# A change to a kernel

A Trainium2 kernel in raw Bass. Each change is traced through the code before it is run; then its result is given, and at the end why.

## The inputs

From the reference program:

~~~python
kernel_name = 'mk_macaron_d1_jaxref_r8_cac156'
_drawn_inputs = setup_inputs
def setup_inputs(seed: int=0):
    np.random.seed(seed)
    _w = jnp.asarray
    def _L0_attn_setup():
        import jax, jax.numpy as jnp
        import numpy as np
        B, M, D, H, K, V = (4, 256, 128, 16, 64, 64)
        key = jax.random.key(seed)
        ks = jax.random.split(key, 5)
        return {'x': jax.random.normal(ks[0], (B, M, D), dtype=jnp.float32), 'P_q': jax.random.normal(ks[1], (H, D, K), dtype=jnp.float32) * 0.02, 'P_k': jax.random.normal(ks[2], (H, D, K), dtype=jnp.float32) * 0.02, 'P_v': jax.random.normal(ks[3], (H, D, V), dtype=jnp.float32) * 0.02, 'P_o': jax.random.normal(ks[4], (H, D, V), dtype=jnp.float32) * 0.02}
    _L0_attn_in = _L0_attn_setup()
    def _L0_ffn_setup():
        import jax, jax.numpy as jnp
        import numpy as np
        B, S, H = (2, 256, 128)
        E, F, K = (64, 64, 8)
        G, TG = (8, 4)
        SCALE = 2.5
        F_SH = 64
        def _gate(x, gate_w, gate_bias):
            scores = jax.nn.sigmoid(x @ gate_w.T)
            sc = scores + gate_bias[None, :]
            T = x.shape[0]
            group_scores = jax.lax.top_k(sc.reshape(T, G, E // G), 2)[0].sum(-1)
            _, gidx = jax.lax.top_k(group_scores, TG)
            gmask = jnp.zeros((T, G), sc.dtype).at[jnp.arange(T)[:, None], gidx].set(1.0)
            smask = jnp.repeat(gmask, E // G, axis=1)
            masked = jnp.where(smask > 0, sc, -jnp.inf)
            _, tidx = jax.lax.top_k(masked, K)
            tw = jnp.take_along_axis(scores, tidx, axis=1)
            tw = tw / (tw.sum(-1, keepdims=True) + 1e-20)
            return (tidx, tw * SCALE)
        key = jax.random.key(seed)
        ks = jax.random.split(key, 9)
        def w(k, shape, fan_in):
            return jax.random.normal(k, shape, jnp.float32) / np.float32(np.sqrt(fan_in))
        return {'hidden_states': jax.random.normal(ks[0], (B, S, H), jnp.float32), 'gate_w': w(ks[1], (E, H), H), 'gate_bias': jax.random.normal(ks[2], (E,), jnp.float32) * 0.01, 'We_gate': w(ks[3], (E, H, F), H), 'We_up': w(ks[4], (E, H, F), H), 'We_down': w(ks[5], (E, F, H), F), 'Ws_gate': w(ks[6], (H, F_SH), H), 'Ws_up': w(ks[7], (H, F_SH), H), 'Ws_down': w(ks[8], (F_SH, H), F_SH)}
    _L0_ffn_in = _L0_ffn_setup()
    _d = {'L0_attn_x': _L0_attn_in['x'], 'L0_attn_P_q': _L0_attn_in['P_q'], 'L0_attn_P_k': _L0_attn_in['P_k'], 'L0_attn_P_v': _L0_attn_in['P_v'], 'L0_attn_P_o': _L0_attn_in['P_o'], 'L0_ffn_gate_w': _L0_ffn_in['gate_w'], 'L0_ffn_gate_bias': _L0_ffn_in['gate_bias'], 'L0_ffn_We_gate': _L0_ffn_in['We_gate'], 'L0_ffn_We_up': _L0_ffn_in['We_up'], 'L0_ffn_We_down': _L0_ffn_in['We_down'], 'L0_ffn_Ws_gate': _L0_ffn_in['Ws_gate'], 'L0_ffn_Ws_up': _L0_ffn_in['Ws_up'], 'L0_ffn_Ws_down': _L0_ffn_in['Ws_down']}
    _x0 = _d['L0_attn_x']
    _d['L0_attn_x'] = jax.random.normal(jax.random.fold_in(jax.random.key(seed), 1), (16, 256, 128), dtype=_x0.dtype)
    del _x0
    return _d
def setup_inputs(seed=0):
    import zlib
    import numpy as np
    out = dict(_drawn_inputs(seed))
    spreads = {}
    factors = {'L0_attn_P_q': 6.67, 'L0_attn_P_k': 8.0}
    for name, (base, spread) in spreads.items():
        noise = np.random.default_rng([zlib.crc32(name.encode()), seed]).standard_normal(out[name].shape)
        drawn = base * np.exp(spread * noise) if base else spread * noise
        out[name] = jnp.asarray(drawn.astype(out[name].dtype))
    for name, factor in factors.items():
        out[name] = (out[name] * factor).astype(out[name].dtype)
    return out
~~~

## The kernel

This version passes the check below. Parts that the changes do not touch are left out, as marked.

~~~python
from contextlib import ExitStack
from dataclasses import dataclass
import concourse.bass as bass
from concourse import mybir
F32 = mybir.dt.float32
F32R = mybir.dt.float32r
BF16 = mybir.dt.bfloat16
I32 = mybir.dt.int32
ALU = mybir.AluOpType
# ... lines 10 to 16 stand in the diff
F = 64
NG = 8
TOPK = 8
TOPK_GROUPS = 4
PAIRS = E // 2
SLOTS = PAIRS + 1
H = 16
HD = 64
SEQ = 256
CT = 4
CHUNK = CT * P
# ... lines 28 to 37 left out
LEAD_A = 3
SPARSE = 4
DENSE = 4
TILES = (TOPK * SPARSE * CHUNK - E) // P + E
QUADS_R = -(-TILES // CT)
ROWS = QUADS_R * CHUNK
# ... lines 44 to 54 stand in the diff
@dataclass(frozen=True)
class Route:
    n: int
    front: int
    chunk: int
# ... lines 60 to 67 left out
FIRST = routes_of([(0, True), (1, True), (4, False), (5, False), (6, False), (7, False), (2, True), (3, True)])
SECOND = routes_of([(0, False), (1, False), (2, False), (3, False), (4, True), (5, True), (6, True), (7, True)],
# ... lines 70 to 78 left out
def persistent_buffers(ctx, nc):
    def sb(name, shape, dt=F32):
        return ctx.enter_context(nc.sbuf_tensor("r_" + name, shape, dt))
# ... lines 82 to 90 left out
    b.top8 = sb("top8", [P, CT, TOPK])
# ... lines 92 to 96 left out
    b.val, b.ptop = sb("val", [P, SPARSE, CT * E]), sb("ptop", [P, SPARSE, CT, TOPK])
    b.eqt = sb("eqt", [P, TOPK, E])
    b.idx = sb("idx", [P, 2, SPARSE * CT, TOPK], I32)
    b.w8 = sb("w8", [P, 2, SPARSE * CT, TOPK])
    b.wsum, b.winv = sb("wsum", [P, CT]), sb("winv", [P, CT])
    b.cnt_i, b.cnt_p = sb("cnt_i", [P, E], I32), sb("cnt_p", [P, E], I32)
    b.scan = sb("scan", [P, 2, PAD + E])
# ... lines 104 to 110 stand in the diff
    def space(pool):
        if done[0] >= 1:
            pool.wait_ge(spare_cleared, done[0])
        nc.gpsimd.memset(b.spare[:, :], 0.0).then_inc(spare_cleared, 1)
        done[0] += 1
    return space
def router(ctx, nc, tag, order, w, x_all, b, x_rows, f):
    me = Parts()
    def sem(name):
        return ctx.enter_context(nc.semaphore(tag + name))
# ... lines 121 to 124 left out
    plan_step = sem("plan_step")
    rank_done, rank_read, place_step = sem("rank_done"), sem("rank_read"), sem("place_step")
    weigh_step = sem("weigh_step")
    idx_done, scattered = sem("idx_done"), sem("scattered")
# ... lines 129 to 136 left out
    def on_tensor(pe, misc, take_misc):
# ... lines 138 to 155 left out
        def count():
# ... lines 157 to 164 left out
            nc.tensor.matmul(misc[:, 0:CT * E], w["before"][:, :], b.mask[:, k, :], start=True, stop=False)
# ... lines 166 to 168 left out
    def on_scalar(act, misc):
# ... lines 170 to 176 left out
        def sigmoid(r):
            act.wait_ge(logits_done, r.front + 1)
            if r.dense >= 1:
                before = max(q.n for q in order[:r.n] if q.dense >= 0)
                act.wait_ge(route_step, steps_before(order, before + 1))
# ... lines 182 to 188 left out
    def on_vector(dve, misc):
        tt, V = nc.vector.tensor_tensor, nc.vector
# ... lines 191 to 219 left out
        def clear_run():
            V.memset(b.run[:, 0, 0:E], 0.0).then_inc(run_zero, 1)
# ... lines 222 to 316 left out
        def plan(i):
            scan = b.scan
            if i > 1:
                dve.wait_ge(plan_step, i - 1)
            if i == 0:
                dve.wait_ge(count_done, 1)
                V.tensor_scalar(b.cnt_i[:, :], misc[:, 0:E], float(P - 1), None, ALU.add).then_inc(count_read, 1)
                return
            if i == 1:
                dve.wait_ge(count_read, 1)
                ins = V.tensor_scalar(b.cnt_p[:, :], b.cnt_i[:, :], 7, 7, ALU.logical_shift_right,
                                      ALU.logical_shift_left)
            elif i == 2:
                dve.wait_ge(w["padded"], 1)
                ins = V.tensor_copy(scan[:, 0, PAD:], b.cnt_p[:, :])
            elif i < 9:
                k = 1 << (i - 3)
                src, dst = (i - 3) % 2, (i - 2) % 2
                ins = tt(scan[:, dst, PAD:], scan[:, src, PAD:], scan[:, src, PAD - k:PAD + E - k], ALU.add)
            elif i == 9:
                ins = tt(b.behind[:, :, :], scan[:, 0, PAD:].rearrange("p (a e) -> p a e", a=1).to_broadcast([P, CT, E]),
                         w["tile_no"][:, :].rearrange("p (t a) -> p t a", a=1).to_broadcast([P, CT, E]), ALU.is_le)
            elif i == 10:
# ... lines 340 to 347 stand in the diff
            val, ptop = b.val[:, k, :], b.ptop[:, k]
            if i == 0:
                dve.wait_ge(rank_done, k + 1)
                dve.wait_ge(plan_step, 8)
                V.scalar_tensor_tensor(by_tile(val, E), by_tile(misc[:, 0:CT * E], E), 1.0, start, ALU.add, ALU.add)\
                    .then_inc(rank_read, 1)
            elif i == 1:
                dve.wait_ge(rank_read, k + 1)
                tt(val, val, b.mask[:, k, :], ALU.mult).then_inc(place_step, 1)
            elif i == 2:
                dve.wait_ge(place_step, 2 * k + 1)
                V.memset(b.hold[:, 3:4], 0.0)
                for t in range(CT):
                    ins = V.max(ptop[:, t, :], b.val[:, k, t * E:(t + 1) * E])
                ins.then_inc(place_step, 1)
            elif i == 3:
                dve.wait_ge(place_step, 2 * k + 2)
                V.tensor_scalar(b.idx[:, f, CT * k:CT * (k + 1), :], ptop, -1.0, None, ALU.add).then_inc(idx_done, 1)
# ... lines 366 to 396 left out
    def on_gpsimd(pool):
        veps, moments, rstd = b.veps, b.moments, b.rstd
        def rstd_of(r):
            pool.wait_ge(ln_step, LN_STEPS * r.front + 2)
            nc.gpsimd.tensor_tensor(veps[:, :], moments[:, :, 1], w["eps"][:, 0:CT], ALU.add).then_inc(rstd_step, 1)
            pool.wait_ge(rstd_step, 2 * r.front + 1)
            if r.front >= 1:
                pool.wait_ge(ln_step, LN_STEPS * r.front)
            nc.gpsimd.tensor_tensor(rstd[:, :], veps[:, :], w["minus_half"][:, :], ALU.pow).then_inc(rstd_step, 1)
        def dispatch(i, spaced=True):
            tile, half = divmod(i, 2)
            k, t = divmod(tile, CT)
            if t == 0 and half == 0:
                pool.wait_ge(idx_done, k + 1)
            for j in HALVES[half]:
                nc.gpsimd.indirect_dma_start(
                    x_rows[:, :], bass.IndirectOffsetOnAxis(ap=b.idx[:, f, CT * k + t, j:j + 1], axis=0),
                    b.xk[:, k, t, :], None).then_inc(scattered, 16)
                if spaced:
                    b.space(pool)
        return rstd_of, dispatch
    def on_sync(sp, mix_rows):
# ... lines 419 to 426 left out
    me.route_step, me.mixT_done, me.mix_stored, me.scattered = route_step, mixT_done, mix_stored, scattered
    me.plan_step, me.weigh_step, me.xn_turned = plan_step, weigh_step, xn_turned
    me.on_tensor, me.on_scalar, me.on_vector, me.on_gpsimd, me.on_sync = on_tensor, on_scalar, on_vector, on_gpsimd, on_sync
    return me
def combiner(nc, x_all, b, y_rows, r, f, g_buf, gathered, added):
    TILES_EACH = SPARSE * CT
    times_before = [f * len(range(i, TILES_EACH, GBUFS)) for i in range(GBUFS)]
    added_before = f * TILES_EACH * TOPK
    def on_gpsimd(pool):
        def gather(t, js=range(TOPK), spaced=True):
            if t >= GBUFS and js[0] == 0:
                pool.wait_ge(added, added_before + TOPK * (t - GBUFS + 1))
            for j in js:
                nc.gpsimd.indirect_dma_start(
                    g_buf[:, t % GBUFS, j, :], None, y_rows[:, :],
                    bass.IndirectOffsetOnAxis(ap=b.idx[:, f, t, j:j + 1], axis=0)).then_inc(gathered[t % GBUFS], 16)
                if spaced:
                    b.space(pool)
        return gather
    def on_vector(dve):
        def add(t, js, chunk_of):
            x = x_all[:, chunk_of[t // CT] * CT + t % CT, :]
            for j in js:
                if j == 0:
                    dve.wait_ge(gathered[t % GBUFS], 16 * TOPK * (times_before[t % GBUFS] + t // GBUFS + 1))
                    if t % CT == 0:
                        dve.wait_ge(r.weigh_step, WEIGH_STEPS * (t // CT + 1))
                else:
                    dve.wait_ge(added, added_before + TOPK * t + j)
                nc.vector.scalar_tensor_tensor(x, g_buf[:, t % GBUFS, j, :], b.w8[:, f, t, j:j + 1], x,
                                               ALU.mult, ALU.add).then_inc(added, 1)
        return add
# ... lines 459 to 465 stand in the diff
    C = banks[4]
    ends = banks[8].rearrange("p (s j n d) -> p s j n d", s=2, j=2, n=CT // 2)[:, :, 0]
# ... lines 468 to 474 stand in the diff
        return 0 <= j < QUADS_ALL
    def on_tensor(pe):
        def turn(j):
            if j == 0:
                for s, v in before_banks:
# ... lines 480 to 486 stand in the diff
                src = b.xk[:, j, t, :] if j < SPARSE else q.xq[:, (j - SPARSE) % 3, t, :]
                mm = nc.tensor.transpose(A[j % 2][:, t * P:(t + 1) * P], src, w["ident"][:, :])
            mm.then_inc(turned, 1)
        expert = {}
        def load_experts(j):
            if j < SPARSE:
                expert[j] = [E] * CT
                return
            i = j - SPARSE
            if i == 0:
                pe.wait_ge(r.plan_step, PLAN_STEPS - 1)
            _, expert[j] = nc.values_load_multi_w_load_instructions(
                b.ids[i:i + 1, :], engines=PE_ONLY, min_val=0, max_val=E,
                skip_runtime_bounds_check_because="the number of 64 experts that end at or before a tile")
        def gate_up(j):
            load_experts(j)
            e = expert[j]
# ... lines 504 to 506 left out
            for t in range(CT):
                wt = w["gu"][:, :, e[t], :] if j < SPARSE else \
                    w["gu"][:, :, bass.ds(e[t], 1), :].rearrange("p k a f -> p k (a f)")
# ... lines 510 to 512 left out
        def turn_hid(j):
            pe.wait_ge(hid_done, j + 1)
            if j >= 1:
                pe.wait_ge(hT_copied, j)
            for u in range(2):
                mm = nc.tensor.transpose(C[:, u * P:(u + 1) * P], q.hid[:, j % 2, u * P:(u + 1) * P], w["ident"][:, :])
            mm.then_inc(hid_turned, 1)
        def down(j):
            e = expert.pop(j)
            pe.wait_ge(hT_copied, j + 1)
# ... lines 523 to 528 stand in the diff
                if i < 0:
                    wt = w["wd"][rows, E, :]
                elif side:
                    wt = q.wd_high[rows, i % HIGH_BUFS, n, :]
                else:
                    wt = w["wd"][rows, bass.ds(e[t], 1), :].rearrange("p a h -> p (a h)")
                mm = nc.tensor.matmul(ends[:, side, n, :], q.hidT[rows, j % 2, n, :], wt,
                                      start=True, stop=True)
            mm.then_inc(y_done, 1)
# ... lines 538 to 547 left out
    def on_scalar(act):
# ... lines 549 to 553 left out
        def silu(j):
# ... lines 555 to 557 left out
            nc.scalar.activation(q.sg[:, j % 2, :].rearrange("p (t f) -> p t f", f=F),
                                 B[j % 2].rearrange("p (t n) -> p t n", n=P)[:, :, 0:F], ACT.Silu).then_inc(sg_done, 1)
        def copy_hidT(j):
            act.wait_ge(hid_turned, j + 1)
            if j >= 2:
                act.wait_ge(y_done, j - 1)
            nc.scalar.copy(q.hidT[:, j % 2, :, :], C[:, 0:2 * P].rearrange("p (t n) -> p t n", n=P))\
                .then_inc(hT_copied, 1)
# ... lines 566 to 573 left out
    def on_vector(dve):
        def gated(j):
# ... lines 576 to 578 left out
            nc.vector.tensor_tensor(q.hid[:, j % 2, :].rearrange("p (t f) -> p t f", f=F),
                                    B[j % 2].rearrange("p (t n) -> p t n", n=P)[:, :, F:P],
                                    q.sg[:, j % 2, :].rearrange("p (t f) -> p t f", f=F), ALU.mult).then_inc(hid_done, 1)
        def take_y(j):
            dve.wait_ge(y_done, j + 1)
            if j < SPARSE:
                x = x_all[:, chunk_tiles(chunk_of[j]), :].rearrange("p (n s) d -> p s n d", s=2)
                for side in range(2):
                    ins = nc.vector.scalar_tensor_tensor(x[:, side], ends[:, side], 0.5, x[:, side],
                                                         ALU.mult, ALU.add)
# ... lines 589 to 591 left out
            if i >= YBUFS:
                dve.wait_ge(y_stored[i % YBUFS], 16 * (i // YBUFS))
            nc.vector.tensor_copy(q.yq[:, i % YBUFS, :, :].rearrange("p (n s) d -> p n s d", s=2),
                                  ends.rearrange("p s n d -> p n s d"))\
                .then_inc(y_read, 1)
        def step(j):
            if ok(j - 1):
                gated(j - 1)
# ... lines 600 to 605 stand in the diff
        def load(i):
            if i == 0:
                sp.wait_ge(r.scattered, 16 * TOPK * CT * SPARSE)
# ... lines 609 to 639 stand in the diff
    def sb(name, shape, dt=F32):
        return ctx.enter_context(nc.sbuf_tensor(tag + name, shape, dt))
    q = Parts()
    q.xq, q.xqT = sb("xq", [P, 3, CT, D]), sb("xqT", [P, 2, CHUNK])
    q.wd_high = sb("wd_high", [P, HIGH_BUFS, CT // 2, D])
    q.sg, q.hid = sb("sg", [P, 2, CT * F]), sb("hidq", [P, 2, CT * F])
    q.hidT, q.yq = sb("hidT", [P, 2, CT // 2, P]), sb("yq", [P, YBUFS, CT, D])
    return q
def dense_buffers(ctx, nc, tag, b):
    def sb(name, shape, dt=F32):
        return ctx.enter_context(nc.sbuf_tensor(tag + name, shape, dt))
# ... lines 651 to 656 left out
def dense(ctx, nc, tag, w, x_all, gate_bank, up_bank, acc, misc, d, mix_rows, r, routes, ready=None, split=None, before_banks=()):
    def sem(name):
        return ctx.enter_context(nc.semaphore(tag + name))
    pair_done, chunk_done = sem("pair_done"), sem("chunk_done")
    silu_done, gated, weighted = sem("silu_done"), sem("gated"), sem("weighted")
    yT_done, y_turned, x_updated = sem("yT_done"), sem("y_turned"), sem("x_updated")
# ... lines 663 to 671 left out
    def on_tensor(pe, take_misc):
        def up(g):
# ... lines 674 to 680 left out
            rows = F if p == PAIRS else P
            experts = slice(2 * p, 2 * p + rows // F)
# ... lines 683 to 692 left out
        def down(g):
# ... lines 694 to 700 left out
            rows = F if p == PAIRS else P
            mm = nc.tensor.matmul(acc[:, :], w["wd"][0:rows, 2 * p, :], d.hid[0:rows, g % HIDS, :],
                                  start=(p == 0), stop=(p == PAIRS))
# ... lines 704 to 711 left out
        def slot(g, drain=False):
            ups, downs, _, turn = parts(g, drain)
# ... lines 714 to 720 left out
    def on_scalar(act):
        def silu(g):
            c, p = divmod(g, SLOTS)
            rows = F if p == PAIRS else P
# ... lines 725 to 732 left out
        def slot(g, drain=False):
            ups, _, copy, _ = parts(g, drain)
# ... lines 735 to 739 left out
    def on_vector(dve):
        def gated_product(g):
            rows = F if g % SLOTS == PAIRS else P
            dve.wait_ge(silu_done, g + 1)
            nc.vector.tensor_tensor(d.hid[0:rows, g % HIDS, :], up_bank[g % 3][0:rows, :], d.hid[0:rows, g % HIDS, :],
                                    ALU.mult).then_inc(gated, 1)
        def weighted_product(g):
# ... lines 747 to 755 left out
            nc.vector.tensor_tensor(d.hid[:, g % HIDS, :], d.mix_wide[:, n % 2, p % SPREAD, :], d.hid[:, g % HIDS, :],
                                    ALU.mult).then_inc(weighted, 1)
        def update_x(c):
            dve.wait_ge(y_turned, c + 1)
            t = x_all[:, chunk_tiles(routes[c].chunk), :].rearrange("p t d -> p (t d)")
            nc.vector.tensor_tensor(t, misc[:, :], t, ALU.add).then_inc(x_updated, 1)
        def slot(g, between, drain=False):
            ups, _, _, update = parts(g, drain)
# ... lines 764 to 771 left out
    def on_sync(sp, store_mix):
        def spread(c, n):
# ... lines 774 to 781 left out
            if c == 0 and n == 0:
                at = 1
                for h in range(2):
                    sp.dma_start(d.mix_wide[h * F:(h + 1) * F, 0, 0:1, :],
                                 group[:, h, 0:1, :].to_broadcast([F, 1, CHUNK])).then_inc(first_spread, 16)
            for h in range(2):
                sp.dma_start(d.mix_wide[h * F:(h + 1) * F, n % 2, at:SPREAD, :],
                             group[:, h, at:SPREAD, :].to_broadcast([F, SPREAD - at, CHUNK])).then_inc(mix_spread[n % 2], 16)
        return spread
    p = Parts()
    p.silu_done, p.gated, p.x_updated, p.yT_done, p.weighted = silu_done, gated, x_updated, yT_done, weighted
    p.on_tensor, p.on_scalar, p.on_vector, p.on_sync = on_tensor, on_scalar, on_vector, on_sync
    return p
def row_norm(ctx, nc, w, x_all):
    TB = SEQ // P
    def sb(name, shape, dt=F32):
        return ctx.enter_context(nc.sbuf_tensor("n_" + name, shape, dt))
    def sem(name):
        return ctx.enter_context(nc.semaphore("n_" + name))
# ... lines 801 to 810 left out
    def on_tensor(pe, bank):
# ... lines 812 to 816 left out
    def on_scalar(act, bank):
        def xT_high(n, side):
            act.wait_ge(xn_turned, n + 1)
            nc.scalar.copy(xT_hi[:, side, :], bank[:, 0:SEQ]).then_inc(xT_hi_done, 1)
        return xT_high
    def on_vector(dve, bank):
# ... lines 823 to 845 left out
    def on_gpsimd(pool):
        def rstd_of(n):
            pool.wait_ge(ln_step, LN_STEPS * n + 2)
            nc.gpsimd.tensor_tensor(veps[:, :], moments[:, :, 1], w["eps"][:, 0:veps.shape[1]], ALU.add)\
                .then_inc(rstd_step, 1)
            pool.wait_ge(rstd_step, 2 * n + 1)
            nc.gpsimd.tensor_tensor(rstd[:, :], veps[:, :], w["minus_half"][:, 0:TB], ALU.pow)\
                .then_inc(rstd_step, 1)
        return rstd_of
# ... lines 855 to 857 left out
    parts.on_tensor, parts.on_scalar, parts.on_vector, parts.on_gpsimd = on_tensor, on_scalar, on_vector, on_gpsimd
    return parts
A_ROUTE, A_COUNT, A_PLAN, A_RANK, A_DISPATCH = 14, 44, 45, 48, 49
A_HEAD, A_MIX = 47, 55
GATHER_STEP, ADD_LAG = 3, 4
def attention(nc, w, x_all, banks, psum, rows, b, mix_rows, y_rows, first, second, gathered, added):
# ... lines 864 to 869 left out
    chunk_of = [q.chunk for q in FIRST if q.sparse >= 0]
# ... lines 871 to 877 left out
    with ExitStack() as ctx:
        def sb(name, shape, dt=F32):
            return ctx.enter_context(nc.sbuf_tensor("a_" + name, shape, dt))
        def sem(name):
            return ctx.enter_context(nc.semaphore("a_" + name))
# ... lines 883 to 897 left out
        yT_done, y_turned, x_updated = sem("yT_done"), sem("y_turned"), sem("x_updated")
# ... lines 899 to 903 left out
        second.d = Parts()
        second.d.xn, second.d.score = sb("xn_head", [P, CT, D]), sb("score_head", [P, CT * E])
        second.d.mix, second.d.mixT = sb("mix_head", [P, CT * E]), sb("mixT_head", [P, CHUNK // 2])
# ... lines 907 to 933 left out
        def _(pe):
# ... lines 935 to 937 left out
            _, _, turn_mix, count, rank = second.on_tensor(pe, k_bank, take_k)
# ... lines 939 to 994 left out
            def project_v(c, k):
                s, _ = at(c, k)
# ... lines 997 to 1011 left out
            def score(c, k, pair):
                s, _ = at(c, k)
# ... lines 1014 to 1029 left out
            def turn_prob(c, k, g, live):
                s, _ = at(c, k)
# ... lines 1032 to 1046 left out
            def weigh_values(c, k, live, last):
                s, _ = at(c, k)
# ... lines 1049 to 1061 left out
            def output(c, k, last):
# ... lines 1063 to 1065 left out
                if quad == 0:
                    pe.wait_ge(yT_done, b)
                    if not (isinstance(c, int) and c == 0 and k < LEAD_A):
                        pe.wait_ge(x_updated, b)
# ... lines 1070 to 1111 left out
        def _(act):
            xT_high = rows.on_scalar(act, acc)
            _, _, copy_mixT = second.on_scalar(act, k_bank)
            def front_xT(b_):
# ... lines 1116 to 1118 left out
                nc.scalar.copy(front_xT_of(b_), k_bank[:, 0:SEQ]).then_inc(c_xT, 1)
# ... lines 1120 to 1122 left out
            def exps(c, k):
                s, _ = at(c, k)
# ... lines 1125 to 1138 left out
            def copy_q(c, k):
                s, _ = at(c, k)
# ... lines 1141 to 1145 left out
            def copy_v(c, k):
                s, _ = at(c, k)
# ... lines 1148 to 1152 left out
            def copy_k(c, k):
                s, _ = at(c, k)
# ... lines 1155 to 1159 left out
            def copy_probT(c, k):
                s, _ = at(c, k)
# ... lines 1162 to 1167 left out
            def copy_y(c, k):
                _, b = at(c, k)
                act.wait_ge(out_done, QUADS * b)
                nc.scalar.copy(yT[:, :], acc[:, 0:SEQ]).then_inc(yT_done, 1)
            def slot(c, k, last):
# ... lines 1173 to 1184 left out
                if k % QUADS == 1 and k // QUADS + 1 < NB:
                    if k >= LEAD_A:
                        act.wait_ge(x_updated, at(c, k)[1])
# ... lines 1188 to 1196 left out
        def _(dve):
            ln_moments, ln_apply, xT_low = rows.on_vector(dve, acc)
            _, _, clear_run, route, plan, place, _ = second.on_vector(dve, k_bank)
            add = comb.on_vector(dve)
            V = nc.vector
# ... lines 1202 to 1220 left out
            def front_sigmoid(b_):
                dve.wait_ge(c_exp, b_ + 1)
                V.tensor_scalar(front_score(b_), front_score(b_), 1.0, None, ALU.add).then_inc(c_plus, 1)
                dve.wait_ge(c_plus, b_ + 1)
                done = (c_half, second.score_done)[b_ % 2]
                V.reciprocal(front_score(b_), front_score(b_)).then_inc(done, 1)
# ... lines 1227 to 1245 left out
            def normalise(c, k, pair):
                s, _ = at(c, k)
# ... lines 1248 to 1257 left out
            def copy_o(c, k):
                s, _ = at(c, k)
# ... lines 1260 to 1264 left out
            def maxima(c, k, pair):
                s, _ = at(c, k)
# ... lines 1267 to 1273 left out
                nc.vector.tensor_scalar(bias[:, i, pair, :, :], top[:, i, pair, :, :], -HD ** -0.5, None,
                                        ALU.mult).then_inc(bias_done, 1)
            def update_x(c, k):
                _, b = at(c, k)
                dve.wait_ge(y_turned, b)
                t = x_all[:, row_tiles(b - 1), :].rearrange("p t d -> p (t d)")
                nc.vector.tensor_tensor(t, acc[:, SEQ:2 * SEQ], t, ALU.add).then_inc(x_updated, 1)
# ... lines 1281 to 1311 left out
        def _(pool):
            rstd_of = rows.on_gpsimd(pool)
            _, dispatch = second.on_gpsimd(pool)
            gather = comb.on_gpsimd(pool)
            def front_rstd(b_):
                pool.wait_ge(c_ln, LN_STEPS * b_ + 2)
                nc.gpsimd.tensor_tensor(b.veps[:, 0:TB], b.moments[:, 0:TB, 1], w["eps"][:, 0:TB], ALU.add)\
# ... lines 1319 to 1324 left out
            for k in range(STEPS):
                for i in lists_of(k):
                    gather(i // TOPK, (i % TOPK,), spaced=False)
                if k >= A_DISPATCH:
                    dispatch(k - A_DISPATCH, spaced=False)
                if front_row(k, 6) is not None:
                    front_rstd(front_row(k, 6))
                if moments_row(k) is not None:
                    rstd_of(moments_row(k))
# ... lines 1334 to 1340 stand in the diff
    def taker(self, pe):
        def take(sem, value):
            if self.reader is not None:
                pe.wait_ge(*self.reader)
            self.reader = (sem, value)
# ... lines 1346 to 1353 left out
ROW_AT = 16
def route_steps(at, r, g, per_slot):
    k = per_slot * (g - at - T_ROUTE)
# ... lines 1357 to 1359 left out
        at = g - (PLACE_AT + 1 + PLACE_GAP * k)
        if at == 0:
            yield "place", k, range(PLACE_STEPS)
        at = g - (WEIGH_AT + WEIGH_STEPS * k)
        if 0 <= at < WEIGH_STEPS:
            yield "weigh", k, range(at, at + 1)
def ffn_first(nc, w, x_all, psum, b, mix_rows, x_rows, y_rows, zero, r, rows, x, dr):
# ... lines 1367 to 1369 left out
    chunk_of = [q.chunk for q in sparse_of]
    NS = SLOTS * DENSE
    with ExitStack() as ctx:
        def sem(name):
            return ctx.enter_context(nc.semaphore("f1_" + name))
        with ExitStack() as room:
            d = dense_buffers(room, nc, "f1_", b)
            gw_raw = room.enter_context(nc.sbuf_tensor("f1_gw_raw", [E, D], F32))
            landing = room.enter_context(nc.sbuf_tensor("f1_landing", [P, 3, H * HD], F32))
        q = quad_buffers(ctx, nc, "f1q_")
# ... lines 1380 to 1390 left out
        def load_gate_up(eng, j):
            e = slice(j * GROUP, (j + 1) * GROUP)
            eng.dma_start(w["gu"][:, 0, e, :], dr["wg"][e].rearrange("e d f -> d e f")).then_inc(experts_landed[j], 16)
            eng.dma_start(w["gu"][:, 1, e, :], dr["wu"][e].rearrange("e d f -> d e f")).then_inc(experts_landed[j], 16)
        def ready(pe, p):
            if p == PAIRS:
                pe.wait_ge(shared_landed, 64)
            elif 2 * p % GROUP == 0:
# ... lines 1399 to 1405 stand in the diff
            take_misc = misc_rows.taker(pe)
            turn_xn, logits, turn_mix, count, rank = r.on_tensor(pe, misc, take_misc)
            turn_row = rows.on_tensor(pe, misc)
            slot, quad = dn.on_tensor(pe, take_misc), qd.on_tensor(pe)
            def turn_po(i):
# ... lines 1411 to 1443 left out
            for j in range(QUAD_STEPS):
                quad(j)
                if j == ROW_AT + 4:
                    pe.wait_ge(rows.ln_step, LN_STEPS)
                    turn_row()
        @block.scalar
        def _(act):
# ... lines 1451 to 1496 left out
        def _(dve):
# ... lines 1498 to 1544 left out
        def _(pool):
            rstd_of, dispatch = r.on_gpsimd(pool)
# ... lines 1547 to 1562 left out
            nc.gpsimd.memset(w["before"][:, :], 1.0).then_inc(const_step, 1)
# ... lines 1564 to 1567 left out
            nc.gpsimd.affine_select(out=w["before"][:, :], in_=w["before"][:, :], compare_op=ALU.is_gt, fill=0.0,
# ... lines 1569 to 1574 left out
                                    fill=1.0, base=0, pattern=[[-1, P]], channel_multiplier=1)\
                .then_inc(w["padded"], 1)
            waiting = list(FIRST[1:])
            for i, slot_ in enumerate(SCATTER_AT):
                while waiting and FIRST_AT[waiting[0].n] < slot_:
                    rstd_of(waiting.pop(0))
# ... lines 1581 to 1587 stand in the diff
            spread, quad = dn.on_sync(sp, store_mix), qd.on_sync(sp)
            def load_down(j):
                e = slice(j * GROUP, (j + 1) * GROUP)
                sp.dma_start(w["wd"][0:F, e, :], dr["wd"][e].rearrange("e f h -> f e h")).then_inc(experts_landed[j], 16)
                n = min(GROUP, E - 1 - j * GROUP)
                e = slice(j * GROUP, j * GROUP + n)
                sp.dma_start(w["wd"][F:P, e, :], dr["wd"][e.start + 1:e.stop + 1].rearrange("e f h -> f e h"))\
                    .then_inc(experts_landed[j], 16)
                if n < GROUP:
                    sp.dma_start(w["wd"][F:P, E - 1, :], dr["wd"][0]).then_inc(experts_landed[j], 16)
            def load_tiles(a, b_, landed):
                sp.dma_start(x_all[:, a:b_, :], x[:, a:b_, :]).then_inc(landed, 16)
            def load_shared():
                sp.dma_start(w["gu"][:, 0, E, :], dr["sg"]).then_inc(shared_landed, 16)
                sp.dma_start(w["gu"][:, 1, E, :], dr["su"]).then_inc(shared_landed, 16)
                for side in range(2):
                    sp.dma_start(w["wd"][side * F:(side + 1) * F, E, :], dr["sd"]).then_inc(shared_landed, 16)
            def load_po():
                sp.dma_start(w["po"][:, :].rearrange("d (h v) -> d h v", v=HD), dr["po"].rearrange("h d v -> d h v"))\
                    .then_inc(po_landed, 16)
            def load_attention(i):
                sp.dma_start(landing[:, i, :].rearrange("d (h k) -> d h k", k=HD),
                             dr[attn[i]].rearrange("h d k -> d h k")).then_inc(attn_landed[i], 16)
            load_tiles(0, CT, x_first)
            sp.dma_start(gw_raw[:, :], dr["gw"]).then_inc(gw_landed, 16)
            sp.dma_start(w["bias"][:, :], dr["gb"]).then_inc(bias_landed, 16)
# ... lines 1614 to 1617 left out
            for c in range(DENSE):
# ... lines 1619 to 1634 left out
                        load_tiles(2 * CT, 4 * CT, x_last)
                    elif c == 1 and n < 3:
                        load_attention(n)
            sp.wait_ge(dn.x_updated, DENSE)
            for i in range(QUADS_R + STORE_LAG):
# ... lines 1640 to 1650 stand in the diff
    NS = SLOTS * DENSE
    with ExitStack() as ctx:
        def sem(name):
            return ctx.enter_context(nc.semaphore("f2_" + name))
        d = dense_buffers(ctx, nc, "f2_", b)
        q = quad_buffers(ctx, nc, "f2q_")
        g_buf = ctx.enter_context(nc.sbuf_tensor("f2_g", [P, GBUFS, TOPK, D], F32))
# ... lines 1658 to 1664 stand in the diff
        among, in_dense = SECOND[6], (SECOND[5], SECOND[7])
        @block.tensor
        def _(pe):
            take_misc = misc_rows.taker(pe)
            turn_xn, logits, turn_mix, count, rank = r.on_tensor(pe, misc, take_misc)
            slot, quad = dn.on_tensor(pe, take_misc), qd.on_tensor(pe)
            def dense_slot(g, drain=False):
                slot(g, drain)
                for q_ in in_dense:
                    at = SECOND_AT[q_.n]
                    if g == at + T_TURN:
                        turn_xn(q_)
                    if g == at + T_LOGITS:
                        logits(q_)
                    if g == at + T_ROUTE + 9:
                        turn_mix(q_)
            for g in range(SLOTS):
                dense_slot(g)
            for g in range(SLOTS, SLOTS + 5):
# ... lines 1684 to 1692 stand in the diff
            for g in range(SLOTS, NS + 5):
                dense_slot(g)
        @block.scalar
        def _(act):
            copy_xT, sigmoid, copy_mixT = r.on_scalar(act, misc)
            slot, quad = dn.on_scalar(act), qd.on_scalar(act)
            def dense_slot(g):
                slot(g)
                for q_ in in_dense:
                    at = SECOND_AT[q_.n]
                    if g == at + T_TURN:
                        copy_xT(q_, free=(dn.gated, SLOTS * (q_.dense - 1)))
                    if g == at + T_LOGITS:
                        sigmoid(q_)
                    if g == at + T_ROUTE + 9:
                        copy_mixT(q_)
            for g in range(SLOTS):
                dense_slot(g)
            for g in range(SLOTS, SLOTS + 5):
# ... lines 1712 to 1720 stand in the diff
            for g in range(SLOTS, NS + 5):
                dense_slot(g)
        @block.vector
        def _(dve):
            ln_moments, ln_apply, _, route, _, _, weigh = r.on_vector(dve, misc)
            slot, quad = dn.on_vector(dve), qd.on_vector(dve)
            add = comb.on_vector(dve)
# ... lines 1728 to 1731 left out
            def dense_slot(g, drain=False):
                def between():
                    if drain:
                        return
                    for q_ in in_dense:
                        at = SECOND_AT[q_.n]
                        for i in route_steps(at, q_, g, 3):
                            route(q_, i)
                        if g == at + T_MOMENTS:
                            ln_moments(q_)
                        if g == at + T_APPLY:
                            ln_apply(q_)
                    if WEIGH_FROM <= g < SLOTS:
                        weigh_some(2 * (g - WEIGH_FROM), 2)
                    for t in range(SPARSE * CT):
                        part = g - (C_FROM + (11 * t) // 2)
                        if part in (0, 1):
                            add(t, range(4 * part, 4 * part + 4), chunk_of)
                slot(g, between, drain)
            for g in range(SLOTS):
                dense_slot(g)
            for g in range(SLOTS, SLOTS + 5):
                dense_slot(g, True)
            for j in range(QUAD_STEPS):
                quad(j)
                if j == Q_AT + T_MOMENTS:
                    ln_moments(among)
                if j == Q_AT + T_APPLY + 1:
                    ln_apply(among)
                for i in route_steps(Q_AT + 2, among, j, 2):
                    route(among, i)
                weigh_some(2 * (SLOTS - WEIGH_FROM) + j, 1)
            for g in range(SLOTS, NS + 5):
                dense_slot(g)
        @block.gpsimd
        def _(pool):
            rstd_of, dispatch = r.on_gpsimd(pool)
            gather = comb.on_gpsimd(pool)
            for i in range(dispatched, 2 * SPARSE * CT):
# ... lines 1771 to 1777 stand in the diff
            for t in range(SPARSE * CT):
                if t == last:
                    rstd_of(in_dense[1])
                gather(t)
        @block.sync
        def _(sp):
            store_mix = r.on_sync(sp, mix_rows)
            spread, quad = dn.on_sync(sp, store_mix), qd.on_sync(sp)
            def store_x(c, sem_, value):
                sp.wait_ge(sem_, value)
                sp.dma_start(out[:, chunk_tiles(c), :], x_all[:, chunk_tiles(c), :]).then_inc(stored, 16)
# ... lines 1789 to 1792 left out
            store_x(dense_of[0].chunk, dn.x_updated, 1)
            for i in range(QUADS_R + STORE_LAG):
                quad(i)
            for c in range(1, DENSE):
                for n in range(GROUPS):
                    if c > 1 or n >= 2:
                        spread(c, n)
                    if (c, n) in STORE_AFTER:
                        k = STORE_AFTER[c, n]
                        store_x(chunk_of[k], comb.added, comb.added_before + TOPK * CT * (k + 1))
# ... lines 1803 to 1805 left out
            sp.wait_ge(stored, 16 * (DENSE + SPARSE))
def macaron(nc, x, P_q, P_k, P_v, P_o, gate_w, gate_bias, We_gate, We_up, We_down, Ws_gate, Ws_up, Ws_down, out):
    B, M, _ = x.shape
    tiles = B * M // P
    dr = {"pq": P_q, "pk": P_k, "pv": P_v, "po": P_o, "gw": gate_w, "wg": We_gate, "wu": We_up, "wd": We_down,
# ... lines 1811 to 1813 left out
    out_v = out.rearrange("b (t p) d -> p (b t) d", p=P)
    mix_rows = [nc.dram_tensor(f"mix_rows{i}", (E, CHUNK), F32, kind="Internal").ap() for i in range(DENSE)]
    x_rows = nc.dram_tensor("x_rows", (ROWS, D), F32, kind="Internal").ap()
    y_rows = nc.dram_tensor("y_rows", (ROWS, D), F32, kind="Internal").ap()
    with ExitStack() as ctx:
        def sb(name, shape, dt=F32):
            return ctx.enter_context(nc.sbuf_tensor(name, shape, dt))
        x_all = sb("x_all", [P, tiles, D])
        w = {"gu": sb("gu", [P, 2, E + 1, F]), "wd": sb("wd", [P, E + 1, D])}
        w["gw"], w["bias"], w["ident"] = sb("gw", [P, E]), sb("gate_bias", [P, E]), sb("ident", [P, P])
        w["ident_b"], w["mask"] = sb("ident_b", [P, P], BF16), sb("mask", [P, 2 * P], BF16)
        w["ones"], w["before"] = sb("ones", [P, P], BF16), sb("before", [P, P], BF16)
        w["earlier"], w["minus_half"], w["eps"] = sb("earlier", [P, E]), sb("minus_half", [P, CT]), sb("eps", [P, CT])
        w["tile_i"], w["tile_no"] = sb("tile_i", [P, CT], I32), sb("tile_no", [P, CT])
        w["padded"] = ctx.enter_context(nc.semaphore("padded"))
        gathered = [ctx.enter_context(nc.semaphore(f"gathered{i}")) for i in range(GBUFS)]
        added = ctx.enter_context(nc.semaphore("added"))
        banks = ctx.enter_context(nc.psum_tensor("banks", [P, 8 * 512], F32))
        psum = [banks[:, i * 512:(i + 1) * 512] for i in range(8)] + [banks[:, 5 * 512:7 * 512]]
        b = persistent_buffers(ctx, nc)
        b.space = spacer(nc, b, ctx.enter_context(nc.semaphore("spare_cleared")))
        first = router(ctx, nc, "r1_", FIRST, w, x_all, b, x_rows, 0)
        second = router(ctx, nc, "r2_", SECOND, w, x_all, b, x_rows, 1)
        with ExitStack() as early:
            for kind in ("pq", "pk", "pv"):
                for part in ("_hi", "_lo"):
                    w[kind + part] = early.enter_context(nc.sbuf_tensor(kind + part, [P, H * HD], F32R))
            w["po"] = early.enter_context(nc.sbuf_tensor("po", [P, H * HD], F32))
            rows = row_norm(early, nc, w, x_all)
# ... lines 1843 to 1849 stand in the diff
def kernel(**inputs):
    import numpy as _np
    import concourse.bacc as _bacc
    from concourse import mybir as _mybir
    from concourse.bass_utils import run_bass_kernel_spmd as _run
# ... lines 1855 to 1865 left out
~~~

## The check

Each version is built for the chip and then run in the instruction-level simulator with its race detector on. The run must end, and the outputs must be finite and agree with the reference within bounds. A version can fail by a data race, a semaphore race, a deadlock, NaN or inf, wrong values, a read of memory that it has not written, or a refusal by the build. The simulator fills memory that was never written with NaN and refuses most reads of bytes that still belong to an earlier tile.

## Change 1, to the kernel above

~~~diff
--- before.py
+++ after.py
@@ -10,7 +10,7 @@
 ACT = mybir.ActivationFunctionType
 AX_X = mybir.AxisListType.X
 PE_ONLY = [mybir.EngineType.PE]
-SP_ONLY = [mybir.EngineType.SP]
+POOL_ONLY = [mybir.EngineType.Pool]
 P = 128
 D = 128
 E = 64
@@ -44,11 +44,11 @@
 QUADS_ALL = SPARSE + QUADS_R
 PAD = E // 2
 YBUFS, STORE_LAG, GBUFS = 3, 6, 3
-HIGH_BUFS = 6
+HIGH_BUFS = 4
 HALVES = (range(0, TOPK // 2), range(TOPK // 2, TOPK))
 DENSE_STEPS = 25
 SPARSE_STEPS = 23
-PLAN_STEPS = 13
+PLAN_STEPS = 14
 PLACE_STEPS = 4
 W_STEPS = 3
 WEIGH_STEPS = W_STEPS * CT + 5
@@ -104,7 +104,7 @@
     b.behind = sb("behind", [P, CT, E])
     b.spare = sb("spare", [P, 2 * P])
     b.owner, b.ids = sb("owner", [P, CT]), sb("ids", [P, CT], I32)
-    b.ids_in = sb("ids_in", [P, CT], I32)
+    b.wrap, b.ids_high = sb("wrap", [P, CT]), sb("ids_high", [P, CT], I32)
     return b
 def spacer(nc, b, spare_cleared):
     done = [0]
@@ -340,8 +340,10 @@
                 ins = V.tensor_reduce(b.owner[:, :], b.behind[:, :, :], AX_X, ALU.add)
             elif i == 11:
                 ins = V.tensor_copy(b.ids[:, :], b.owner[:, :])
+            elif i == 12:
+                ins = V.tensor_scalar(b.wrap[:, :], b.owner[:, :], 0.0, float(E), ALU.is_equal, ALU.mult)
             else:
-                ins = V.tensor_scalar(b.ids_in[:, :], b.owner[:, :], float(E - 1), None, ALU.min)
+                ins = V.scalar_tensor_tensor(b.ids_high[:, :], b.owner[:, :], -1.0, b.wrap[:, :], ALU.add, ALU.add)
             ins.then_inc(plan_step, 1)
         def place(k, i):
             start = b.scan[:, 0, PAD - 1:PAD + E - 1].rearrange("p (a e) -> p a e", a=1).to_broadcast([P, CT, E])
@@ -459,7 +461,7 @@
     c = Parts()
     c.added, c.added_before, c.on_gpsimd, c.on_vector = added, added_before, on_gpsimd, on_vector
     return c
-def quads(ctx, nc, tag, w, x_all, banks, b, q, x_rows, y_rows, r, chunk_of, wd_rows, before_banks=()):
+def quads(ctx, nc, tag, w, x_all, banks, b, q, x_rows, y_rows, r, chunk_of, before_banks=()):
     def sem(name):
         return ctx.enter_context(nc.semaphore(tag + name))
     A, B = (banks[0], banks[1]), (banks[2], banks[3])
@@ -468,7 +470,7 @@
     loaded = [sem(f"loaded{i}") for i in range(3)]
     turned, xT_copied, gu_done, sg_done = sem("turned"), sem("xT_copied"), sem("gu_done"), sem("sg_done")
     hid_done, hid_turned, y_done = sem("hid_done"), sem("hid_turned"), sem("y_done")
-    hT_copied = sem("hT_copied")
+    hT_copied, high_copied = sem("hT_copied"), sem("high_copied")
     y_read = sem("y_read")
     y_stored = [sem(f"y_stored{i}") for i in range(YBUFS)]
     def ok(j):
@@ -480,7 +482,7 @@
                     pe.wait_ge(s, v)
             if j >= SPARSE:
                 i = j - SPARSE
-                pe.wait_ge(loaded[i % 3], 48 * (i // 3 + 1))
+                pe.wait_ge(loaded[i % 3], 16 * (i // 3 + 1))
             if j >= 2:
                 pe.wait_ge(xT_copied, j - 1)
             for t in range(CT):
@@ -523,6 +525,8 @@
             if j >= 1:
                 pe.wait_ge(y_read, j)
             i = j - SPARSE
+            if i >= 0:
+                pe.wait_ge(high_copied, i + 1)
             for t in range(CT):
                 n, side = divmod(t, 2)
                 rows = slice(side * F, (side + 1) * F)
@@ -600,6 +604,21 @@
             if ok(j - 3):
                 take_y(j - 3)
         return step
+    def on_gpsimd(pool):
+        def copy_high(i):
+            if i == 0:
+                pool.wait_ge(r.plan_step, PLAN_STEPS - 1)
+                pool.wait_ge(r.scattered, 16 * TOPK * CT * SPARSE)
+            if i >= HIGH_BUFS:
+                pool.wait_ge(y_done, SPARSE + i - HIGH_BUFS + 1)
+            _, before = nc.values_load_multi_w_load_instructions(
+                b.ids_high[i:i + 1, 1::2], engines=POOL_ONLY, min_val=0, max_val=E - 1,
+                skip_runtime_bounds_check_because="a count of experts less one, and 63 for none")
+            for n in range(CT // 2):
+                ins = nc.gpsimd.tensor_copy(q.wd_high[:, i % HIGH_BUFS, n, :],
+                                            w["wd"][:, bass.ds(before[n], 1), :].rearrange("p a h -> p (a h)"))
+            ins.then_inc(high_copied, 1)
+        return copy_high
     def on_sync(sp):
         def rows(t, i):
             return t[i * CHUNK:(i + 1) * CHUNK, :].rearrange("(t p) d -> p t d", p=P)
@@ -609,31 +628,18 @@
             if i >= 3:
                 sp.wait_ge(turned, SPARSE + i - 2)
             sp.dma_start(q.xq[:, i % 3, :, :], rows(x_rows, i)).then_inc(loaded[i % 3], 16)
-        def load_high(i):
-            if i == 0:
-                sp.wait_ge(r.plan_step, PLAN_STEPS - 1)
-            if i >= HIGH_BUFS:
-                sp.wait_ge(y_done, SPARSE + i - HIGH_BUFS + 1)
-            _, expert = nc.values_load_multi_w_load_instructions(
-                b.ids_in[i:i + 1, 1::2], engines=SP_ONLY, min_val=0, max_val=E - 1,
-                skip_runtime_bounds_check_because="the smaller of 63 and a count of experts")
-            for n in range(CT // 2):
-                sp.dma_start(q.wd_high[F:P, i % HIGH_BUFS, n, :],
-                             wd_rows[bass.ds(expert[n], 1), :, :].rearrange("a f h -> (a f) h"))\
-                    .then_inc(loaded[i % 3], 16)
         def store(i):
             sp.wait_ge(y_read, SPARSE + i + 1)
             sp.dma_start(rows(y_rows, i), q.yq[:, i % YBUFS, :, :]).then_inc(y_stored[i % YBUFS], 16)
         def step(i):
             if i < QUADS_R:
                 load(i)
-                load_high(i)
             if i >= STORE_LAG:
                 store(i - STORE_LAG)
         return step
     p = Parts()
-    p.y_stored, p.y_done, p.on_tensor, p.on_scalar, p.on_vector, p.on_sync = (
-        y_stored, y_done, on_tensor, on_scalar, on_vector, on_sync)
+    p.y_stored, p.y_done, p.on_tensor, p.on_scalar, p.on_vector, p.on_gpsimd, p.on_sync = (
+        y_stored, y_done, on_tensor, on_scalar, on_vector, on_gpsimd, on_sync)
     p.y_read, p.hid_done = y_read, hid_done
     return p
 def quad_buffers(ctx, nc, tag):
@@ -1334,7 +1340,7 @@
         @block.sync
         def _(sp):
             second.on_sync(sp, mix_rows)(head)
-T_MOMENTS, T_APPLY, T_TURN, T_LOGITS, T_ROUTE = 0, 1, 2, 4, 6
+T_MOMENTS, T_APPLY, T_TURN, T_LOGITS, T_ROUTE = 0, 1, 3, 5, 6
 class Misc:
     def __init__(self):
         self.reader = None
@@ -1399,7 +1405,7 @@
                 j = 2 * p // GROUP
                 pe.wait_ge(experts_landed[j], 80 if j == E // GROUP - 1 else 64)
         dn = dense(ctx, nc, "f1d_", w, x_all, gate_bank, up_bank, acc, misc, d, mix_rows, r, dense_of, ready=ready)
-        qd = quads(ctx, nc, "f1q_", w, x_all, psum, b, q, x_rows, y_rows, r, chunk_of, dr["wd"])
+        qd = quads(ctx, nc, "f1q_", w, x_all, psum, b, q, x_rows, y_rows, r, chunk_of)
         block = ctx.enter_context(nc.Block())
         @block.tensor
         def _(pe):
@@ -1581,7 +1587,12 @@
                 if i == 0:
                     pool.wait_ge(zeroed, 16 * len(CLEAR_AT))
                 dispatch(i)
-            rows.on_gpsimd(pool)(0)
+            copy_high = qd.on_gpsimd(pool)
+            pool.wait_ge(dn.x_updated, DENSE)
+            for i in range(QUADS_R):
+                copy_high(i)
+                if i == ROW_AT + 1 - SPARSE:
+                    rows.on_gpsimd(pool)(0)
         @block.sync
         def _(sp):
             store_mix = r.on_sync(sp, mix_rows)
@@ -1640,11 +1651,11 @@
                 quad(i)
             for side in range(YBUFS):
                 sp.wait_ge(qd.y_stored[side], 16 * len(range(side, QUADS_R, YBUFS)))
-SECOND_AT = {5: 3, 7: 2 * SLOTS + 1}
+SECOND_AT = {5: 6, 7: 2 * SLOTS + 1}
 Q_AT = 6
 C_FROM = SLOTS + 6
 STORE_AFTER = {(1, 7): 0, (2, 4): 1, (3, 1): 2, (3, 6): 3}
-def ffn_second(nc, w, x_all, psum, b, mix_rows, x_rows, y_rows, wd_rows, r, out, dispatched, gathered, added):
+def ffn_second(nc, w, x_all, psum, b, mix_rows, x_rows, y_rows, r, out, dispatched, gathered, added):
     gate_bank, up_bank, acc, misc = psum[0:3], psum[3:6], psum[6], psum[7]
     dense_of = [q for q in SECOND if q.dense >= 0]
     chunk_of = [q.chunk for q in SECOND if q.sparse >= 0]
@@ -1658,7 +1669,7 @@
         r.d = d
         comb = combiner(nc, x_all, b, y_rows, r, 1, g_buf, gathered, added)
         stored, misc_rows = sem("stored"), Misc()
-        qd = quads(ctx, nc, "f2q_", w, x_all, psum, b, q, x_rows, y_rows, r, chunk_of, wd_rows)
+        qd = quads(ctx, nc, "f2q_", w, x_all, psum, b, q, x_rows, y_rows, r, chunk_of)
         dn = dense(ctx, nc, "f2d_", w, x_all, gate_bank, up_bank, acc, misc, d, mix_rows, r, dense_of,
                    split=SLOTS, before_banks=((qd.y_read, QUADS_ALL),))
         block = ctx.enter_context(nc.Block())
@@ -1684,9 +1695,9 @@
                 slot(g, True)
             for j in range(QUAD_STEPS):
                 quad(j)
-                if j == Q_AT + T_TURN + 2:
+                if j == Q_AT + T_TURN + 1:
                     turn_xn(among)
-                if j == Q_AT + T_LOGITS + 2:
+                if j == Q_AT + T_LOGITS + 1:
                     logits(among)
                 if j == Q_AT + T_ROUTE + 16:
                     turn_mix(among)
@@ -1712,9 +1723,9 @@
                 slot(g, True)
             for j in range(QUAD_STEPS):
                 quad(j)
-                if j == Q_AT + T_TURN + 2:
+                if j == Q_AT + T_TURN + 1:
                     copy_xT(among, free=(dn.gated, SLOTS))
-                if j == Q_AT + T_LOGITS + 2:
+                if j == Q_AT + T_LOGITS + 1:
                     sigmoid(among)
                 if j == Q_AT + T_ROUTE + 16:
                     copy_mixT(among)
@@ -1771,7 +1782,11 @@
                 if i == dispatched + 3:
                     rstd_of(in_dense[0])
                 dispatch(i)
-            rstd_of(among)
+            copy_high = qd.on_gpsimd(pool)
+            for i in range(QUADS_R):
+                copy_high(i)
+                if i == Q_AT + 1 - SPARSE:
+                    rstd_of(among)
             for side in range(YBUFS):
                 pool.wait_ge(qd.y_stored[side], 16 * len(range(side, QUADS_R, YBUFS)))
             last = (2 * (SECOND_AT[7] - C_FROM)) // 11 + 2
@@ -1843,7 +1858,7 @@
             with nc.sbuf_tensor("zero", [P, CHUNK], F32) as zero:
                 ffn_first(nc, w, x_all, psum, b, mix_rows, x_rows, y_rows, zero, first, rows, x_v, dr)
             attention(nc, w, x_all, banks, psum, rows, b, mix_rows, y_rows, first, second, gathered, added)
-        ffn_second(nc, w, x_all, psum, b, mix_rows, x_rows, y_rows, We_down, second, out_v, tiles // (SEQ // P) * (H // 4) - A_DISPATCH,
+        ffn_second(nc, w, x_all, psum, b, mix_rows, x_rows, y_rows, second, out_v, tiles // (SEQ // P) * (H // 4) - A_DISPATCH,
                    gathered, added)
 _INS = ["L0_attn_x", "L0_attn_P_q", "L0_attn_P_k", "L0_attn_P_v", "L0_attn_P_o", "L0_ffn_gate_w", "L0_ffn_gate_bias",
         "L0_ffn_We_gate", "L0_ffn_We_up", "L0_ffn_We_down", "L0_ffn_Ws_gate", "L0_ffn_Ws_up", "L0_ffn_Ws_down"]
~~~

### Trace

1. Hunks in order.
 - `SP_ONLY` becomes `POOL_ONLY`.
 - `HIGH_BUFS` goes 6→4 and `PLAN_STEPS` 13→14.
 - `b.ids_in` gives way to `b.wrap` (F32) and `b.ids_high` (I32), both [P, 4].
 - Plan steps 12 and 13 are rewritten.
 - `quads` loses `wd_rows` and gains semaphore `high_copied`; the `loaded` target goes 48→16; `down` gets a wait.
 - SP's `load_high` goes and Pool's `copy_high` comes.
 - `T_TURN` goes 2→3, `T_LOGITS` 4→5, `SECOND_AT[5]` 3→6, and the offsets for `among` go from +2 to +1.
 - Pool streams in both ffn blocks interleave `copy_high` with the rstd call. `ffn_second` loses an argument, and its call matches.

2. Plan arithmetic. Step 0 increments `count_read`; steps 1 to 13 increment `plan_step`, reaching 13 = `PLAN_STEPS - 1`. Step 12 waits for 11 and reads `owner`, written by step 10. Step 13 waits for 12, so `wrap` has landed. `place` waits for 8, the last scan step, unchanged. PE waits for 13 where `ids` needs 11. If a stream issued a literal 13 plan steps, PE and Pool would hang. The callers of `plan` are left out and appear in no hunk; the printed `place` caller uses `range(PLACE_STEPS)`, so a symbolic bound is likely but not seen.

3. Does `ids_high` name the right row of `w["wd"]`? `load_down` puts expert e+1 in `w["wd"][F:P, e, :]`, and `dr["wd"][0]` in `w["wd"][F:P, E - 1, :]`. Owner 0 gives wrap 64, so 0 - 1 + 64 = 63: expert 0. Owner 1 gives 0: expert 1. Owner 63 gives 62: expert 63. Owner 64 (no expert) gives 63, in range. All values are exact in fp32 before the I32 write. The slice `1::2` gives tiles 1 and 3, and `before[n]` pairs with `t = 2n + 1`, the `side == 1` tiles in `down`. The indexing is right.

4. Operands. `nc.gpsimd.tensor_copy` runs SBUF to SBUF, F32, [P, 128] to [P, 128], starting at partition 0. GpSimd cannot touch PSUM, and none is used. The low half copied (expert `before[n]`) is never read, since `side == 1` takes rows F:P. The dynamic slice has the form PE already uses. `scalar_tensor_tensor` takes an immediate and two SBUF tensors, both starting at partition 0.

5. Handshake on `wd_high`. Slot i % 4. TILES = 16320 // 128 + 64 = 191, so QUADS_R = 48.
 - i = 0 to 3: no reuse wait.
 - i = 4: waits for `y_done` ≥ 5, which is `down(4)`, the reader of slot 0 (its i is 0).
 - i = 20: waits for 21, which is `down(20)`, old i = 16, slot 0.
 - i = 47: waits for 48, which is `down(47)`, old i = 43, slot 3.
 
 PE waits for `high_copied` ≥ i + 1. Only the second of two copies increments; is the first covered? The Trainium skill's GPSIMD engine page says that each Q7 core serves its own partitions, starts N+1 after finishing its share of N, and that an instruction completes only when all eight cores' writes have landed. So completion of copy n=1 implies copy n=0, and neither reads the other.

6. Semaphore targets at `loaded`. Each i used to add 16 + 2·16 = 48; now only the `xq` load adds, 16 per use. For i = 47: slot 2, target 16·16 = 256, and i = 2, 5, …, 47 is 16 uses. The load of i is issued only after `turned` reaches SPARSE + i - 2, whose PE turn waited for the previous load of that slot, so increments of two loads do not mix.

7. Do Pool's reads of `w["wd"]` follow their DMAs? In the first block Pool waits for `dn.x_updated` ≥ 4. That follows PE's dense chunks, which waited through `ready` for `experts_landed` of every group, 80 on the last to cover the extra `E - 1` load, and 64 on `shared_landed`. Nothing rewrites `wd` later. The second block only reads.

8. Overlaid memory. In the first block `q` is allocated after `room` closed, so `wd_high` may lie over `d`, and now partitions 0 to 63 are written too. `x_updated` ≥ 4 comes after the last y turn, hence after the last use of hidden and mix tiles, and it is the same gate SP uses before writing `xq`. `wd_high` starts 6144 + 4096 = 10240 bytes into `q` and ends at 14336. `dense_buffers` is left out, so an exact overlay map cannot be formed, but the end of `q` moved down by 2048 bytes. In the second block `d` and `q` both stay live at separate addresses.

9. Could the new Pool order deadlock the first block? The rstd call follows `copy_high(13)`, which needs `down(13)`. That needs `take_y(12)` (DVE step 15), `gated(13)` (DVE step 14) and `high_copied` ≥ 10. DVE's moments appear to sit near `ROW_AT` = 16, in left-out lines, and its `quad(16)` does `gated(15)` and `take_y(13)`. So `down(13)` does not depend on DVE passing the apply. Then `copy_high(14)` follows rstd and feeds `down(18)`; PE's `turn_row` sits at step 20, and rstd needs only moments issued earlier. No cycle.

10. Second block. rstd of `among` comes after `copy_high(3)`, which has no `y_done` wait. DVE's moments at j = 6 need `take_y(3)`, a sparse quad; apply at j = 8 comes after `take_y(5)`, whose i = 1 copy is already issued. `copy_high(4)` feeds `down(8)`. Later copies precede the `y_stored` waits and the gathers; SP's stores do not wait for gathers. Pool's wait for `scattered` ≥ 16·8·4·4 = 2048 equals all 128 dispatch DMAs, issued beforehand. This also closes.

11. Shifted slots. For `among`, turn stays at 6+3+1 = 10 and logits at 6+5+1 = 12, as before. Route 5 now has moments 6, apply 7, turn 9, logits 11, route from 12, turn_mix 21, within chunk 0 of 33 slots. Pool's rstd at i = 15 + 3 = 18 waits for moments at slot 6, and nothing DVE needs before then comes from later dispatches. Route 7: turn 70, logits 72, route 73. Chunk 1's y turn lands at most about slot 70; a `take_misc` wait there asks for `x_updated`, which DVE reaches without needing route 7's turn. Rstd 7 sits at t = 7, after `gather(6)`, which needs tile 3's adds, around slots 55 and 56, before DVE's apply at 68. In the first block logits at +5 still precede route at +6. The bodies of `parts` and of the first-block schedule are left out.

12. Register load. `copy_high(0)` waits for `plan_step` 13 before Pool reads `ids_high`; all 128 rows are written, and rows 0 to 47 are read. The next writer is the other router's plan in the attention block, and the last index load precedes the last copy, down, store and SP's final wait.

13. Weighing. No fault follows from the printed lines. The riskiest new access is Pool's full-partition write of `wd_high` over `room`'s old bytes, closed by `pool.wait_ge(dn.x_updated, DENSE)`, with the reuse side closed by `pool.wait_ge(y_done, SPARSE + i - HIGH_BUFS + 1)`. What remains open is the unseen plan callers and the shifted slots in the first block, where a hang would be the likeliest trouble. The forecast is a pass.

Verdict before the run: it passes the check (chance of passing: 83 in 100).

### Result

The version passed the check. It also gave the right result on a Trainium2 chip.

## Why change 1 passed

A near version failed with a data race:

~~~text
RaceCondition: Serialization hazard (Pool instruction with Q7 core 4 writing SBUF partitions 64-79 then Pool instruction with Q7 core 0 writing SBUF partitions 64-79): the earlier instruction is Pool instruction #294 and engine Pool is only synchronized with Pool instructions through #292 when the current instruction issues; two Q7 cores both reading, or both writing, the same 16 SBUF partitions at the same time can corrupt data and hang the Pool engine (seen on trn2 hardware). Make the Pool engine wait for the earlier instruction's completion before it issues the current one.
Earlier instruction:
[cut]
~~~

From that version to this one:

~~~diff
--- before.py
+++ after.py
@@ -616,6 +616,6 @@
                 skip_runtime_bounds_check_because="a count of experts less one, and 63 for none")
             for n in range(CT // 2):
-                ins = nc.gpsimd.tensor_copy(q.wd_high[F:P, i % HIGH_BUFS, n, :],
-                                            w["wd"][F:P, bass.ds(before[n], 1), :].rearrange("p a h -> p (a h)"))
+                ins = nc.gpsimd.tensor_copy(q.wd_high[:, i % HIGH_BUFS, n, :],
+                                            w["wd"][:, bass.ds(before[n], 1), :].rearrange("p a h -> p (a h)"))
             ins.then_inc(high_copied, 1)
         return copy_high
~~~

The place most easily broken is Pool's new copy, `ins = nc.gpsimd.tensor_copy(q.wd_high[:, i % HIGH_BUFS, n, :],`. Only rows F:P are ever used, because `down` reads `q.wd_high[rows, i % HIGH_BUFS, n, :]` for side 1 alone, so the full-height copy looks wasteful.

The near version copied `F:P` on both sides. The message reports core 4 writing SBUF partitions 64-79 in Pool instruction #294, then core 0 writing the same partitions. Pool was synchronized only through #292.

Q7 cores are counted from the operand's start partition. An operand starting at 0 gives partitions 64-79 to core 4; one starting at 64 gives them to core 0. Program order does not make Pool instructions a barrier between cores, as the Trainium skill's GPSIMD page also says.

The message does not name #294 in the code. Likely it is the last `nc.gpsimd.memset(b.spare[:, :], 0.0)` of a dispatch. `space` waits only for earlier memsets, and neither `dn.x_updated` nor `r.scattered` covers that last one.

With `:` on both operands, every printed Pool compute instruction starts at partition 0, so each core stays on its own 16 partitions. The rule comes from the message and the settled core map. The two copies differ only in partition range, so the run ties the hazard to it. This version also passed on the chip.

The trace in hindsight. The forecast was right. The trace still closed the deciding risk only partly. Step 4 noted the copy "starting at partition 0" and that its low half is never read, but did not ask why it is copied. Step 5 compared only the two copies with each other, never with the preceding memset or another Pool instruction. Step 13 called the overlay over `room` the riskiest access, which is not where the near version broke.

Steps 2, 8, 9 and 11 rested partly on left-out lines: the plan callers, `dense_buffers`, the first block's DVE moments, and `parts` with `take_misc`. The pass settles those doubts for the simulator run: no hang or overlay fault appeared. The chip run gave the right result.

To carry over. When a change adds a GpSimd compute instruction, compare the start partition of its operands with those of the Pool instructions around it. If the starts differ and nothing waits for the earlier one's completion, two Q7 cores can meet on the same 16 partitions, even in unrelated buffers.
